# Buffering of the per-token expert weight and tie-sum tiles in the layer-0 mixture-of-experts stage

A Trainium2 kernel in Tile, reviewed for correctness before it was run.

## The reference

~~~python
import numpy as np
import jax
import jax.numpy as jnp
def _softmax(x, axis=-1):
    return jax.nn.softmax(x, axis=axis)
def _gelu(x):
    return jax.nn.gelu(x, approximate=True)
def _silu(x):
    return jax.nn.silu(x)
def _sigmoid(x):
    return jax.nn.sigmoid(x)
def _layernorm(x, axis=-1, eps=1e-05):
    m = jnp.mean(x, axis=axis, keepdims=True)
    v = jnp.var(x, axis=axis, keepdims=True)
    return (x - m) / jnp.sqrt(v + eps)
def _scatter_add(tgt, idx, src, axis=0):
    return tgt.at[idx].add(src)
def _segment_sum(src, seg, n):
    return jax.ops.segment_sum(src, seg, n)
kernel_name = 'mk_seq_preln_d2_jaxref_r8_3889a9'
def setup_inputs(seed: int=0):
    np.random.seed(seed)
    _w = jnp.asarray
    def _L0_attn_setup():
        import jax, jax.numpy as jnp
        import numpy as np
        import math
        D_MODEL = 256
        NUM_HEAD = 16
        HEAD_DIM = D_MODEL // NUM_HEAD
        def _trunc_normal(key, shape, std):
            return jax.random.truncated_normal(key, -3.0, 3.0, shape, dtype=jnp.float32) * std
        key = jax.random.key(seed)
        kx, kp, ko = jax.random.split(key, 3)
        b, s = (4, 256)
        x = jax.random.normal(kx, (b, s, D_MODEL), dtype=jnp.float32)
        sigma_p = math.sqrt(2.0 / (D_MODEL + 3 * D_MODEL))
        w_project = _trunc_normal(kp, (3 * D_MODEL, D_MODEL), sigma_p)
        sigma_o = math.sqrt(2.0 / (D_MODEL + D_MODEL))
        w_out = _trunc_normal(ko, (D_MODEL, D_MODEL), sigma_o)
        return {'x': x, 'w_project': w_project, 'w_out': w_out}
    _L0_attn_in = _L0_attn_setup()
    def _L0_ffn_setup():
        import jax, jax.numpy as jnp
        import numpy as np
        TOP_K = 2
        key = jax.random.key(seed)
        k1, k2, k3, k4, k5 = jax.random.split(key, 5)
        B, S, H, O, E = (2, 128, 256, 256, 8)
        hidden_states = jax.random.normal(k1, (B, S, H), dtype=jnp.float32)
        router_w = jax.random.normal(k2, (O * E, H), dtype=jnp.float32) * 0.02
        router_b = jnp.zeros((O * E,), dtype=jnp.float32)
        expert_w = jax.random.normal(k3, (E, O, H), dtype=jnp.float32) * 0.02
        expert_b = jnp.zeros((E, O), dtype=jnp.float32)
        return {'hidden_states': hidden_states, 'router_w': router_w, 'router_b': router_b, 'expert_w': expert_w, 'expert_b': expert_b}
    _L0_ffn_in = _L0_ffn_setup()
    def _L1_attn_setup():
        import jax, jax.numpy as jnp
        import numpy as np
        NUM_HEADS = 16
        NUM_KV_HEADS = 4
        HEAD_DIM = 128
        HIDDEN = 256
        SEQ = 256
        BATCH = 2
        Q_PER_GROUP = NUM_HEADS // NUM_KV_HEADS
        GROUP_SIZE = (Q_PER_GROUP + 2) * HEAD_DIM
        TOTAL_PROJ = NUM_KV_HEADS * GROUP_SIZE
        key = jax.random.key(seed)
        k1, k2, k3 = jax.random.split(key, 3)
        x = jax.random.normal(k1, (SEQ, BATCH, HIDDEN), dtype=jnp.float32)
        w_qkv = jax.random.normal(k2, (TOTAL_PROJ, HIDDEN), dtype=jnp.float32) * 0.02
        w_proj = jax.random.normal(k3, (HIDDEN, NUM_HEADS * HEAD_DIM), dtype=jnp.float32) * 0.02
        return {'x': x, 'w_qkv': w_qkv, 'w_proj': w_proj}
    _L1_attn_in = _L1_attn_setup()
    def _L1_ffn_setup():
        import jax, jax.numpy as jnp
        import numpy as np
        BLOCK_SIZE = 32
        HIDDEN_SIZE = 256
        MLP_DIM = 2048
        NVFP4_LUT = jnp.array([0.0, 0.5, 1.0, 1.5, 2.0, 3.0, 4.0, 6.0, 0.0, -0.5, -1.0, -1.5, -2.0, -3.0, -4.0, -6.0], dtype=jnp.float32)
        def dequant_nvfp4(W_packed, scales, block=BLOCK_SIZE):
            N = W_packed.shape[0]
            low = W_packed & 15
            high = W_packed >> 4 & 15
            idx = jnp.stack([low, high], axis=-1).reshape(N, -1)
            vals = NVFP4_LUT[idx]
            K = vals.shape[1]
            vals = vals.reshape(N, K // block, block) * scales[:, :, None]
            return vals.reshape(N, K)
        key = jax.random.key(seed)
        ks = jax.random.split(key, 7)
        x = jax.random.normal(ks[0], (4, 32, HIDDEN_SIZE), dtype=jnp.float32)
        gate_W_packed = jax.random.randint(ks[1], (MLP_DIM, HIDDEN_SIZE // 2), 0, 32, dtype=jnp.int32)
        gate_scales = jax.random.uniform(ks[2], (MLP_DIM, HIDDEN_SIZE // BLOCK_SIZE), dtype=jnp.float32) * 0.1 + 0.001
        up_W_packed = jax.random.randint(ks[3], (MLP_DIM, HIDDEN_SIZE // 2), 0, 32, dtype=jnp.int32)
        up_scales = jax.random.uniform(ks[4], (MLP_DIM, HIDDEN_SIZE // BLOCK_SIZE), dtype=jnp.float32) * 0.1 + 0.001
        down_W_packed = jax.random.randint(ks[5], (HIDDEN_SIZE, MLP_DIM // 2), 0, 32, dtype=jnp.int32)
        down_scales = jax.random.uniform(ks[6], (HIDDEN_SIZE, MLP_DIM // BLOCK_SIZE), dtype=jnp.float32) * 0.1 + 0.001
        return {'x': x, 'gate_W_packed': gate_W_packed, 'gate_scales': gate_scales, 'up_W_packed': up_W_packed, 'up_scales': up_scales, 'down_W_packed': down_W_packed, 'down_scales': down_scales}
    _L1_ffn_in = _L1_ffn_setup()
    _d = {'L0_attn_x': _L0_attn_in['x'], 'L0_attn_w_project': _L0_attn_in['w_project'], 'L0_attn_w_out': _L0_attn_in['w_out'], 'L0_ffn_router_w': _L0_ffn_in['router_w'], 'L0_ffn_router_b': _L0_ffn_in['router_b'], 'L0_ffn_expert_w': _L0_ffn_in['expert_w'], 'L0_ffn_expert_b': _L0_ffn_in['expert_b'], 'L1_attn_w_qkv': _L1_attn_in['w_qkv'], 'L1_attn_w_proj': _L1_attn_in['w_proj'], 'L1_ffn_gate_W_packed': _L1_ffn_in['gate_W_packed'], 'L1_ffn_gate_scales': _L1_ffn_in['gate_scales'], 'L1_ffn_up_W_packed': _L1_ffn_in['up_W_packed'], 'L1_ffn_up_scales': _L1_ffn_in['up_scales'], 'L1_ffn_down_W_packed': _L1_ffn_in['down_W_packed'], 'L1_ffn_down_scales': _L1_ffn_in['down_scales']}
    _x0 = _d['L0_attn_x']
    _d['L0_attn_x'] = jax.random.normal(jax.random.fold_in(jax.random.key(seed), 1), (4, 512, 256), dtype=_x0.dtype)
    del _x0
    return _d
def reference(L0_attn_x, L0_attn_w_project, L0_attn_w_out, L0_ffn_router_w, L0_ffn_router_b, L0_ffn_expert_w, L0_ffn_expert_b, L1_attn_w_qkv, L1_attn_w_proj, L1_ffn_gate_W_packed, L1_ffn_gate_scales, L1_ffn_up_W_packed, L1_ffn_up_scales, L1_ffn_down_W_packed, L1_ffn_down_scales):
    def _L0_attn_ref(x, w_project, w_out):
        import jax, jax.numpy as jnp
        import numpy as np
        import math
        D_MODEL = 256
        NUM_HEAD = 16
        HEAD_DIM = D_MODEL // NUM_HEAD
        def _trunc_normal(key, shape, std):
            return jax.random.truncated_normal(key, -3.0, 3.0, shape, dtype=jnp.float32) * std
        b, s, d = x.shape
        qkv = jnp.einsum('bsd,od->bso', x, w_project)
        qkv = qkv.reshape(b, s, 3, NUM_HEAD, HEAD_DIM)
        qkv = jnp.transpose(qkv, (2, 0, 3, 1, 4))
        q, k, v = (qkv[0], qkv[1], qkv[2])
        att = jnp.einsum('bhqd,bhkd->bhqk', q, k) / math.sqrt(HEAD_DIM)
        causal = jnp.triu(jnp.ones((s, s), dtype=bool), k=1)
        att = jnp.where(causal[None, None, :, :], jnp.float32(-1000000000.0), att)
        att = jax.nn.softmax(att, axis=-1)
        out = jnp.einsum('bhqk,bhkd->bhqd', att, v)
        out = jnp.transpose(out, (0, 2, 1, 3)).reshape(b, s, d)
        return jnp.einsum('bsd,od->bso', out, w_out)
    def _L0_ffn_ref(hidden_states, router_w, router_b, expert_w, expert_b):
        import jax, jax.numpy as jnp
        import numpy as np
        TOP_K = 2
        B, S, H = hidden_states.shape
        E, O, _ = expert_w.shape
        T = B * S
        h = hidden_states.reshape(T, H)
        logits = (h @ router_w.T + router_b).reshape(T, O, E)
        probs = jax.nn.softmax(logits.astype(jnp.float32), axis=-1)
        w, sel = jax.lax.top_k(probs, TOP_K)
        w = w / jnp.sum(w, axis=-1, keepdims=True)
        w = w.astype(h.dtype)
        t_idx = jnp.arange(T)[:, None, None]
        c = jnp.zeros((T, E), dtype=h.dtype).at[t_idx, sel].add(w)
        expert_out = jnp.einsum('th,eoh->teo', h, expert_w) + expert_b[None, :, :]
        final = jnp.einsum('te,teo->to', c, expert_out)
        return final.reshape(B, S, O)
    def _L1_attn_ref(x, w_qkv, w_proj):
        import jax, jax.numpy as jnp
        import numpy as np
        NUM_HEADS = 16
        NUM_KV_HEADS = 4
        HEAD_DIM = 128
        HIDDEN = 256
        SEQ = 256
        BATCH = 2
        Q_PER_GROUP = NUM_HEADS // NUM_KV_HEADS
        GROUP_SIZE = (Q_PER_GROUP + 2) * HEAD_DIM
        TOTAL_PROJ = NUM_KV_HEADS * GROUP_SIZE
        s, b, _ = x.shape
        qkv = jnp.einsum('sbh,ph->sbp', x, w_qkv)
        qkv = qkv.reshape(s, b, NUM_KV_HEADS, GROUP_SIZE)
        q = qkv[..., :Q_PER_GROUP * HEAD_DIM].reshape(s, b, NUM_HEADS, HEAD_DIM)
        k = qkv[..., Q_PER_GROUP * HEAD_DIM:(Q_PER_GROUP + 1) * HEAD_DIM]
        v = qkv[..., (Q_PER_GROUP + 1) * HEAD_DIM:]
        q = q.transpose(1, 2, 0, 3)
        k = jnp.repeat(k.transpose(1, 2, 0, 3), Q_PER_GROUP, axis=1)
        v = jnp.repeat(v.transpose(1, 2, 0, 3), Q_PER_GROUP, axis=1)
        scale = 1.0 / jnp.sqrt(jnp.asarray(HEAD_DIM, dtype=x.dtype))
        scores = jnp.einsum('bhsd,bhtd->bhst', q, k) * scale
        attn = jax.nn.softmax(scores, axis=-1)
        out = jnp.einsum('bhst,bhtd->bhsd', attn, v)
        out = out.transpose(2, 0, 1, 3).reshape(s, b, NUM_HEADS * HEAD_DIM)
        return jnp.einsum('sbe,he->sbh', out, w_proj)
    def _L1_ffn_ref(x, gate_W_packed, gate_scales, up_W_packed, up_scales, down_W_packed, down_scales):
        import jax, jax.numpy as jnp
        import numpy as np
        BLOCK_SIZE = 32
        HIDDEN_SIZE = 256
        MLP_DIM = 2048
        NVFP4_LUT = jnp.array([0.0, 0.5, 1.0, 1.5, 2.0, 3.0, 4.0, 6.0, 0.0, -0.5, -1.0, -1.5, -2.0, -3.0, -4.0, -6.0], dtype=jnp.float32)
        def dequant_nvfp4(W_packed, scales, block=BLOCK_SIZE):
            N = W_packed.shape[0]
            low = W_packed & 15
            high = W_packed >> 4 & 15
            idx = jnp.stack([low, high], axis=-1).reshape(N, -1)
            vals = NVFP4_LUT[idx]
            K = vals.shape[1]
            vals = vals.reshape(N, K // block, block) * scales[:, :, None]
            return vals.reshape(N, K)
        B, S, H = x.shape
        xt = x.reshape(B * S, H)
        Wg = dequant_nvfp4(gate_W_packed, gate_scales)
        Wu = dequant_nvfp4(up_W_packed, up_scales)
        Wd = dequant_nvfp4(down_W_packed, down_scales)
        gate = jnp.einsum('th,nh->tn', xt, Wg)
        up = jnp.einsum('th,nh->tn', xt, Wu)
        gelu = jnp.tanh(0.7978845608028654 * (gate + 0.044715 * gate ** 3)) * gate * 0.5 + gate * 0.5
        inter = gelu * up
        out = jnp.einsum('tn,hn->th', inter, Wd)
        return out.reshape(B, S, H)
    x = L0_attn_x
    x = x + _L0_attn_ref(_layernorm(x, axis=-1), L0_attn_w_project, L0_attn_w_out)
    x = x + _L0_ffn_ref(_layernorm(x, axis=-1), L0_ffn_router_w, L0_ffn_router_b, L0_ffn_expert_w, L0_ffn_expert_b)
    x = x + _L1_attn_ref(_layernorm(x, axis=-1), L1_attn_w_qkv, L1_attn_w_proj)
    x = x + _L1_ffn_ref(_layernorm(x, axis=-1), L1_ffn_gate_W_packed, L1_ffn_gate_scales, L1_ffn_up_W_packed, L1_ffn_up_scales, L1_ffn_down_W_packed, L1_ffn_down_scales)
    return x
_drawn_inputs = setup_inputs
def setup_inputs(seed=0):
    import zlib
    import numpy as np
    out = dict(_drawn_inputs(seed))
    spreads = {'L0_ffn_router_b': (0.0, 0.1), 'L0_ffn_expert_b': (0.0, 0.1)}
    factors = {'L1_attn_w_qkv': 8.0, 'L1_attn_w_proj': 8.0}
    for name, (base, spread) in spreads.items():
        noise = np.random.default_rng([zlib.crc32(name.encode()), seed]).standard_normal(out[name].shape)
        drawn = base * np.exp(spread * noise) if base else spread * noise
        out[name] = jnp.asarray(drawn.astype(out[name].dtype))
    for name, factor in factors.items():
        out[name] = (out[name] * factor).astype(out[name].dtype)
    return out
~~~

## The kernel before

This version read memory that it had not written, or went out of bounds:

~~~text
RuntimeError: Attempt to read data for sbuf tensor c1_4_3038 (id: 310) accessed memory that's potentially conflicting with
  - c1_2_2278 (line 300, id: 217)
~~~

Parts that the change does not touch are left out, as marked.

~~~python
from contextlib import ExitStack
import concourse.bass as bass
import concourse.tile as tile
from concourse import mybir
from concourse._compat import with_exitstack
from concourse.masks import make_identity
F32 = mybir.dt.float32
BF16 = mybir.dt.bfloat16
I32 = mybir.dt.int32
AF = mybir.ActivationFunctionType
ALU = mybir.AluOpType
AX = mybir.AxisListType
PSUM = bass.MemoryType.PSUM
P = 128
HID = 256
NS, NB = 4, 512
NT = 16
NC = 4
NBLK = 4
EPS = 1e-5
NEG = -1.0e30
NH0 = 16
NE = 8
NKV, HPK = 4, 4
SCALE1 = 1.0 / (128.0**0.5)
NJ = 8
# ... lines 27 to 45 left out
):
    nc = tc.nc
    const = ctx.enter_context(tc.tile_pool(name="const", bufs=1))
    xres = const.tile([P, NT, HID], F32, name="xres")
# ... lines 50 to 61 left out
    ident = const.tile([P, P], F32, name="ident")
    make_identity(nc, ident)
    minus_half = const.tile([P, 4], F32, name="minus_half")
    nc.vector.memset(minus_half, -0.5)
    half_t = const.tile([P, 1], F32, name="half_t")
    nc.vector.memset(half_t, 0.5)
    minus_12 = const.tile([P, 1], F32, name="minus_12")
    nc.vector.memset(minus_12, -12.0)
    last_16 = const.tile([P, 1], F32, name="last_16")
    nc.vector.tensor_scalar(last_16, ident[:, P - 1 : P], 16.0, None, ALU.mult)
    mask32 = const.tile([P, 32], F32, name="mask32")
# ... lines 73 to 75 left out
    fold8 = const.tile([P, 8], F32, name="fold8")
# ... lines 77 to 79 left out
    mask8 = const.tile([P, NS, 8], F32, name="mask8")
    nc.vector.tensor_copy(mask8, fold8.unsqueeze(1).to_broadcast([P, NS, 8]))
    dn = ctx.enter_context(ExitStack())
    ps_dn = dn.enter_context(tc.tile_pool(name="dn", bufs=2, space=PSUM))
    w_ffn0 = ctx.enter_context(ExitStack())
    wa = w_ffn0.enter_context(tc.tile_pool(name="w_ffn0", bufs=1, side="right"))
    rw = wa.tile([P, 2, NE, HID], F32, name="rw")
    ew = wa.tile([P, 2, NE, HID], F32, name="ew")
    b1 = w_ffn0.enter_context(tc.tile_pool(name="f0_1", bufs=1, side="right"))
    b2 = w_ffn0.enter_context(tc.tile_pool(name="f0_2", bufs=2, side="right"))
    b5 = w_ffn0.enter_context(tc.tile_pool(name="f0_5", bufs=8, side="right"))
# ... lines 91 to 99 left out
                return False
            engine, cost, gap, cond = self.next
            return left[engine] > 0 and slot >= self.last + gap and (cond is None or cond())
        def go(self):
            engine, cost = self.next[:2]
            self.last = slot
            self.next = next(self.gen, None)
            return engine, cost
    streams = []
    deferred = []
    def defer(emit, slots=1, last=False):
        deferred.append((slot + slots, emit, last))
    def emit_deferred(last):
        for due in [d for d in deferred if d[0] <= slot and d[2] == last]:
            deferred.remove(due)
            due[1]()
    left = {"PE": 0.0, "DVE": 0.0}
    def fill(**budget):
        nonlocal slot
        slot += 1
        emit_deferred(False)
        for engine, b in budget.items():
            left[engine] = min(left[engine], 0.0) + b
        again = True
        while again:
            again = False
            for stream in list(streams):
                while stream.ready(left):
                    engine, cost = stream.go()
                    left[engine] -= cost
                    again = True
                if stream.next is None:
                    streams.remove(stream)
        emit_deferred(True)
    normed = []
    def norm_pieces(j, pool, small, out, deinterleave=False, cond=None):
        yield need("DVE", 1.0, cond=lambda: not normed and (cond is None or cond()))
        normed.append(j)
        st = small.tile([P, 4, 6], F32, tag="ln_st", name=f"ln_st{j}")
        mv = small.tile([P, 4, 2], F32, tag="ln_mv", name=f"ln_mv{j}")
        rs = small.tile([P, 4], F32, tag="ln_rs", name=f"ln_rs{j}")
        for t in range(4):
            if t == 2:
                yield need("DVE", 1.0)
            nc.vector.bn_stats(st[:, t, :], xres[:, 4 * j + t, :])
            nc.vector.bn_aggr(mv[:, t, :], st[:, t, :])
        yield need("DVE", 0.2)
        v = small.tile([P, 4], F32, tag="rs_v", name=f"rs_v{j}")
        nc.vector.tensor_scalar(v, mv[:, :, 1], EPS, None, ALU.add)
        nc.gpsimd.tensor_tensor(rs, v, minus_half, ALU.pow)
        xn = pool.tile([P, 4, HID], F32, tag="xn", name=f"xn{j}")
        for t in range(4):
            if t % 2 == 0:
                yield need("DVE", 0.9, not t)
            src, dst = xres[:, 4 * j + t, :], xn[:, t, :]
            if deinterleave:
                src = src.rearrange("p (k two) -> p two k", two=2)
                dst = dst.rearrange("p (two k) -> p two k", two=2)
            nc.vector.tensor_scalar(
                dst, src, mv[:, t, 0:1], rs[:, t : t + 1], ALU.subtract, ALU.mult
            )
        out.append(xn)
    def layernorm(j, pool, small, deinterleave=False):
        out = []
        for _ in norm_pieces(j, pool, small, out, deinterleave):
            pass
        normed.clear()
        return out[0]
    def transposed(xn, hc, ps_pool, tag, name):
        ps = ps_pool.tile([P, 4, P], F32, tag=tag, name=name)
        for t in range(4):
            nc.tensor.transpose(ps[:, t, :], xn[:, t, hc * P : (hc + 1) * P], ident)
        return ps
    def normed_T(j, pool, small, ps_pool, tag, deinterleave=False, out_pool=None):
        xn = layernorm(j, pool, small, deinterleave)
        xT = (out_pool or pool).tile([P, 2, 512], F32, tag="xT", name=f"xT{j}")
        for hc in range(2):
            ps = transposed(xn, hc, ps_pool, tag, f"xT_ps{j}_{hc}")
            nc.scalar.copy(xT[:, hc, :], ps.rearrange("p t q -> p (t q)"))
        return xT
    def add_residual(g, ps):
        nc.vector.tensor_tensor(xres[:, g, :], xres[:, g, :], ps, ALU.add)
    xTs = {}
    def dense(ps, g, w, pair):
        xT = xTs[g // 4]
        for hc in range(2):
            nc.tensor.matmul(
                ps, lhsT=xT[:, hc, (g % 4) * P : (g % 4 + 1) * P],
                rhs=w[:, hc, 2 * pair : 2 * pair + 2, :].rearrange("p e o -> p (e o)"),
                start=hc == 0, stop=hc == 1,
            )
    loaded, folded = {}, set()
    def fold_pieces():
        for i, w in enumerate((rw, ew)):
            for c in range(4):
                yield need(
                    "DVE", 1.4, 1, cond=lambda i=i, c=c: slot >= loaded.get((i, c), slot) + 3
                )
                ps = ps_dn.tile([P, 2, HID], F32, tag="dn", name=f"fold{i}_{c}")
                nc.tensor.matmul(
                    ps.rearrange("p e o -> p (e o)"), lhsT=sel[:, 4 * i + c, :], rhs=bp,
                    start=True, stop=True,
                )
                for hc in range(2):
                    to = w[:, hc, 2 * c : 2 * c + 2]
                    nc.vector.tensor_tensor(to, to, ps, ALU.add)
                folded.add((i, c))
    logits, weights, halves = {}, {}, {}
    products_left = 8 * NT
    def hidden_pieces(b):
        out = []
        done = (4 * b - 5, 1)
        last = b == NBLK - 1
        yield from norm_pieces(b, b1, b2, out, cond=lambda: b < 2 or done in halves)
        xT = b2.tile([P, 2, 512], F32, tag="xT", name=f"xT{b}")
        for hc in range(2):
            yield need("PE", 0.5, 0 if hc else 1 + last)
            ps = transposed(out[0], hc, ps_dn, "dn", f"xT_ps{b}_{hc}")
            ps = ps.rearrange("p t q -> p (t q)")
            if hc:
                nc.scalar.activation(xT[:, hc, :], ps, AF.Identity, bias=last_16)
            else:
                nc.scalar.copy(xT[:, hc, :], ps)
        normed.clear()
        xTs[b] = xT
    def logit_pieces():
        nonlocal products_left
        for g in range(NT):
            for pair in range(4):
                yield need(
                    "PE", 1.85,
                    cond=lambda g=g, pair=pair, at=(g - 0.9 + 0.22 * pair if g > 1 else 0.0):
                    g // 4 in xTs and (0, pair) in folded and (g < 2 or g - 2 in weights) and made() >= at,
                )
                if not pair:
                    lg = b2.tile([P, NE, HID], F32, tag="lg", name=f"lg{g}")
                ps = ps_dn.tile([P, 512], F32, tag="dn", name=f"lg_ps{g}_{pair}")
                dense(ps, g, rw, pair)
                products_left -= 1
                nc.scalar.copy(
                    lg[:, 2 * pair : 2 * pair + 2, :].rearrange("p e o -> p (e o)"), ps
                )
            logits[g] = lg, slot
    def result_pieces():
        nonlocal products_left
        for h in range(NT):
            for pair in range(4):
                yield need(
                    "PE", 1.85,
                    cond=lambda h=h, pair=pair: (1, pair) in folded
                    and h in weights and weights[h][1] < slot
                    and (pair < 2 or added.get((h, 0), slot) < slot)
                    and (pair or not h or added.get((h - 1, 1), slot) < slot)
                    and (made() >= h + 1 + 0.22 * pair or not logits),
                )
                c = weights[h][0]
                if pair % 2 == 0:
                    part = b1.tile([P, 4, HID], F32, tag="part", name=f"part{h}_{pair}")
                ps = ps_dn.tile([P, 2, HID], F32, tag="dn", name=f"eo{h}_{pair}")
                dense(ps.rearrange("p e o -> p (e o)"), h, ew, pair)
                products_left -= 1
                for i in range(2):
                    e = 2 * pair + i
                    nc.scalar.mul(part[:, e % 4], ps[:, i], c[:, e : e + 1])
                if pair % 2:
                    halves[h, pair // 2] = part, slot
    steps_made = 0
    def made():
        return steps_made / 17
    def counted(pieces):
        nonlocal steps_made
        for piece in pieces:
            yield piece
            steps_made += 1
    added = {}
    def addition_pieces():
        for g in range(NT):
            for half in range(2):
                yield need(
                    "DVE", 1.55,
                    cond=lambda k=(g, half): k in halves and halves[k][1] < slot,
                )
                part = halves[g, half][0]
                tt = nc.vector.tensor_tensor
                tt(part[:, 0:2], part[:, 0:2], part[:, 2:4], ALU.add)
                tt(part[:, 0], part[:, 0], part[:, 1], ALU.add)
                tt(xres[:, g, :], xres[:, g, :], part[:, 0], ALU.add)
                added[g, half] = slot
    def weight_pieces():
        tt, stt = nc.vector.tensor_tensor, nc.vector.scalar_tensor_tensor
        lessers = []
        for g in range(NT):
            yield need("DVE", 1.25, cond=lambda: g in logits and logits[g][1] < slot)
            d = logits[g][0]
            hi4 = b1.tile([P, 4, HID], F32, tag="hi4", name=f"hi4_{g}")
            lo4 = b1.tile([P, 4, HID], F32, tag="lo4", name=f"lo4_{g}")
            m2 = b1.tile([P, HID], F32, tag="m2", name=f"m2_{g}")
            gap = b1.tile([P, HID], F32, tag="gap", name=f"gap_{g}")
            th = b1.tile([P, HID], F32, tag="th", name=f"th_{g}")
            w1 = b1.tile([P, HID], F32, tag="w1", name=f"w1_{g}")
            c1 = b2.tile([P, NE], F32, tag="c1", name=f"c1_{g}")
            sums = b2.tile([P, NE + 1], F32, tag="sums", name=f"sums_{g}")
            tt(hi4, d[:, 0:4], d[:, 4:8], ALU.max)
            yield need("DVE", 1.25)
            tt(lo4, d[:, 0:4], d[:, 4:8], ALU.min)
            yield need("DVE", 1.4)
            lo2, hi2 = lo4[:, 0:2], lo4[:, 2:4]
            tt(lo2, lo2, lo4[:, 2:4], ALU.max)
            tt(hi2, hi4[:, 0:2], hi4[:, 2:4], ALU.max)
            yield need("DVE", 1.4)
            tt(hi4[:, 0:2], hi4[:, 0:2], hi4[:, 2:4], ALU.min)
            tt(lo2, lo2, hi4[:, 0:2], ALU.max)
            yield need("DVE", 1.7)
            tt(gap, hi2[:, 0], hi2[:, 1], ALU.min)
            tt(m2, lo2[:, 0], lo2[:, 1], ALU.max)
            tt(m2, m2, gap, ALU.max)
            tt(gap, hi2[:, 0], hi2[:, 1], ALU.max)
            tt(gap, gap, m2, ALU.subtract)
            def lesser(th=th, gap=gap, w1=w1):
                nc.scalar.activation(th, gap, AF.Tanh, scale=0.5)
                nc.scalar.activation(w1, th, AF.Identity, bias=half_t, scale=0.5)
                lessers.append(th)
            defer(lesser, 2)
            for e in (0, 4):
                yield need("DVE", 1.25)
                tt(
                    d[:, e : e + 4], d[:, e : e + 4],
                    m2.unsqueeze(1).to_broadcast([P, 4, HID]), ALU.subtract,
                )
            yield need("DVE", 0.7, 1, cond=lambda: lessers)
            lessers.clear()
            owing = b5.tile([P, HID], F32, tag="owing", name=f"owing_{g}_")
            nc.vector.tensor_scalar(gap, gap, 0.0, -1.0, ALU.is_equal, ALU.mult)
            stt(owing, th, -1.0, gap, ALU.add, ALU.add)
            nc.vector.memset(sums[:, NE : NE + 1], 0.0)
            summed_up[g] = [c1, sums, 0]
            for e in range(NE):
                def sum_up(e=e, owing=owing, sums=sums, g=g):
                    spare = b2.tile([P, HID], BF16, tag="spare", name=f"spare_{g}_{e}")
                    nc.scalar.activation(
                        spare, owing, AF.Relu, scale=-1.0, accum_out=sums[:, e : e + 1]
                    )
                    summed_up[g][2] += 1
                defer(sum_up, last=slot % 2 == 1)
                yield need("DVE", 0.95, cond=lambda: len(deferred) < 6)
                junk = b2.tile([P, HID], BF16, tag="junk", name=f"junk_{g}_{e}")
                stt(junk, d[:, e], 0.0, w1, ALU.is_gt, ALU.mult, accum_out=c1[:, e : e + 1])
                if e < NE - 1:
                    less = b5.tile([P, HID], F32, tag="owing", name=f"owing_{g}_{e}")
                    stt(less, d[:, e], 0.0, owing, ALU.is_equal, ALU.add)
                    owing = less
            del logits[g]
    summed_up = {}
    def total_pieces():
        for g in range(NT):
            yield need("DVE", 0.3, cond=lambda: g in summed_up and summed_up[g][2] == NE)
            c1, sums, _ = summed_up.pop(g)
            nc.vector.tensor_tensor(sums[:, :NE], sums[:, :NE], sums[:, 1:], ALU.subtract)
            nc.vector.scalar_tensor_tensor(c1, sums[:, :NE], 0.5, c1, ALU.mult, ALU.add)
            weights[g] = c1, slot
    normed_first = []
    with ExitStack() as l0:
        w0 = l0.enter_context(tc.tile_pool(name="w_l0", bufs=1))
        a1 = l0.enter_context(tc.tile_pool(name="l0_1", bufs=1))
        a2 = l0.enter_context(tc.tile_pool(name="l0_2", bufs=2))
        a3 = l0.enter_context(tc.tile_pool(name="l0_3", bufs=3))
        ps_sc = l0.enter_context(tc.tile_pool(name="l0_sc", bufs=5, space=PSUM))
        ps_mm = l0.enter_context(tc.tile_pool(name="l0_mm", bufs=1, space=PSUM))
        wp = w0.tile([P, 2, 768], F32, name="wp")
        for hc in range(2):
            eng = nc.sync if hc else nc.scalar
            eng.dma_start(out=wp[:, hc, :], in_=w_project[hc * P : (hc + 1) * P, :])
        qk = w0.tile([P, 4, NBLK + 2, NS, P], F32, name="qk")
        maxes = [w0.tile([P, 4, 32], F32, name=f"mx{i}") for i in range(2)]
        va = w0.tile([P, NBLK * NS * NH0 * 17 + 15], F32, name="va")
        per_block = NS * NH0 * 17
        wo = w0.tile([P, 2, HID], F32, name="wo")
        def blank(j, i):
            if i == 4:
                to = va.shape[1] if j == NBLK - 1 else (j + 1) * per_block
                nc.gpsimd.memset(va[:, j * per_block : to], 1.0)
            else:
                nc.gpsimd.tensor_copy(
                    qk[:, i, j].rearrange("p s q -> p (s q)"),
                    mask32[:, i : i + 1].to_broadcast([P, 512]),
                )
        nc.vector.memset(va[:, :per_block], 1.0)
        nc.gpsimd.tensor_copy(
            qk[:, :, 0].rearrange("p g s q -> p g (s q)"),
            mask32[:, :4].unsqueeze(2).to_broadcast([P, 4, 512]),
        )
        nc.gpsimd.memset(qk[:, :, NBLK].rearrange("p g s q -> p g (s q)"), 0.0)
        ident_h = w0.tile([P, P], BF16, name="ident_h")
        nc.gpsimd.tensor_copy(ident_h, ident)
        later = w0.tile([P, P], BF16, name="later")
        nc.gpsimd.memset(later, 0.0)
        nc.gpsimd.affine_select(
            out=later, in_=later, compare_op=ALU.is_ge, fill=NEG,
            base=0, pattern=[[-1, P]], channel_multiplier=1,
        )
        bs = b1.tile([P, 2, 512], F32, tag="hi4", name="bs")
        nc.vector.memset(bs, 0.0)
        for i in range(3):
            nc.sync.dma_start(out=bs[32 * i : 32 * i + 8], in_=bias)
        rows = b1.tile([P, 12, P], BF16, tag="part", name="rows")
        sel = rows[:, :8]
        bp = rows[:, 8:].rearrange("p i q -> p (i q)")
        def blanks(xn):
            after = b2.tile([P, 1], F32, tag="rs_v", name="after")
            nc.gpsimd.tensor_copy(after, xn[:, 3, 0:1])
            for i in range(2):
                nc.gpsimd.memset(maxes[i], 0.0)
            nc.gpsimd.memset(qk[:, :, NBLK + 1].rearrange("p g s q -> p g (s q)"), 0.0)
        def split_biases():
            d = bs[0:96, 0]
            br = b1.tile([P, 512], F32, tag="lo4", name="br")[0:96]
            bh = b1.tile([P, 512], BF16, tag="th", name="bh")[0:96]
            nc.gpsimd.memset(bp, 0.0)
            nc.gpsimd.tensor_scalar(d, d, 0.0625, None, ALU.mult)
            nc.gpsimd.tensor_tensor(d, d, bs[0:96, 1], ALU.subtract)
            nc.gpsimd.tensor_copy(bh, d)
            nc.gpsimd.tensor_copy(bp[0:32], bh[0:32])
            nc.gpsimd.tensor_tensor(br, d, bh, ALU.subtract)
            nc.gpsimd.tensor_copy(bh, br)
            nc.gpsimd.tensor_copy(bp[32:64], bh[32:64])
            nc.gpsimd.tensor_tensor(br, br, bh, ALU.subtract)
            nc.gpsimd.tensor_copy(bp[64:96], br[64:96])
            for i in range(8):
                nc.gpsimd.tensor_copy(sel[:, i, :], mask32[:, i : i + 1].to_broadcast([P, P]))
        def load_pair(w, dram, n):
            e, hc = divmod(n, 2)
            tc.keep_in_program_order(
                nc.sync.dma_start(
                    out=w[:, hc, 2 * e : 2 * e + 2],
                    in_=dram[hc * P : (hc + 1) * P, 2 * e : 2 * e + 2],
                )
            )
        def project(j, xT, half, stage, i):
            at = 256 * (1 - i) + 128 * half
            ps = ps_dn.tile([P, 512], F32, tag="dn", name=f"qk_ps{j}_{half}_{i}")
            for hc in range(2):
                nc.tensor.matmul(
                    ps, lhsT=wp[:, hc, at : at + P],
                    rhs=xT[:, hc].rearrange("p s q -> p (s q)"), start=hc == 0, stop=hc == 1,
                )
            nc.scalar.copy(stage[:, i], ps)
            if i:
                to = 4 + j % 2
                for r in range(8):
                    h = 32 * (r % 4)
                    eng = nc.scalar if j == 0 and r % 2 else nc.sync
                    eng.dma_start(
                        out=qk[h + 4 : h + 20, 2 * half + r // 4, j : to + 1 : to - j].rearrange(
                            "p i s q -> p i (s q)"
                        ),
                        in_=stage[16 * r : 16 * r + 16],
                    )
        def values(j, xT, s):
            ps = ps_dn.tile([P, 2, HID], F32, tag="dn", name=f"v_ps{j}_{s}")
            for i in range(2):
                for hc in range(2):
                    nc.tensor.matmul(
                        ps[:, i], lhsT=xT[:, hc, s + i], rhs=wp[:, hc, 512:768],
                        start=hc == 0, stop=hc == 1,
                    )
            at = j * per_block
            to = va[:, at : at + per_block].rearrange("p (s h d) -> p s h d", s=NS, d=17)
            nc.scalar.copy(
                to[:, s : s + 2, :, 0:16], ps.rearrange("p s (h d) -> p s h d", d=16)
            )
        def inputs_T(j, xn, xT):
            for hc in range(2):
                yield need("PE", 0.5, 1 - hc)
                ps = transposed(xn, hc, ps_dn, "dn", f"x0_ps{j}_{hc}")
                copy = nc.vector.tensor_copy if j == 1 else nc.scalar.copy
                copy(
                    xT[:, hc].rearrange("p s (g b) -> p s g b", b=8),
                    ps.rearrange("p t q -> p (t q)").rearrange(
                        "p (g s b) -> p s g b", s=NS, b=8
                    ),
                )
            normed.clear()
        def projections(j, xT):
            if j > 1:
                for s in (0, 2):
                    yield need("PE", 1.75, 1, cond=lambda: blanked > 5 * j - 10)
                    values(j, xT, s)
            for half in range(2):
                if j or half:
                    stage = a1.tile([P, 2, 512], F32, tag="stage", name=f"stage{j}_{half}")
                else:
                    stage = unused("stage0", "p (i q) -> p i q", i=2)
                for i in range(2):
                    yield need(
                        "PE", 1.75, 0 if half or i else 1,
                        cond=lambda: j < 2 or done >= 8 * j - 12 and blanked >= 5 * j - 5,
                    )
                    project(j, xT, half, stage, i)
                if half == (not j) and j < 2:
                    for s in (0, 2):
                        yield need("PE", 1.75)
                        values(j, xT, s)
        def prepare(j):
            out = []
            yield from norm_pieces(
                j, b1, b2, out, cond=lambda: j == 2 or inputs[2].next is None
            )
            xT = a1.tile([P, 2, NS, P], F32, tag="xT0", name=f"xT0_{j}")
            yield from inputs_T(j, out[0], xT)
            yield from projections(j, xT)
        def unused(name, pattern, **sizes):
            tile = b2.tile([P, NE, HID], F32, tag="lg", name=name)
            return tile.rearrange("p e o -> p (e o)")[:, :1024].rearrange(pattern, **sizes)
        AHEAD = 400
# ... lines 514 to 518 left out
        NBT = len(batches)
# ... lines 520 to 522 left out
        def greatest(n):
            j, s, gs = batches[n]
            nk = (j + 1) * P
            tiles = [ps_sc.tile([P, 512], F32, tag="sc", name=f"s1_{n}_{h}") for h in range(4)]
# ... lines 527 to 550 left out
        def shift(n):
            j, s, gs = batches[n]
            ps = ps_mm.tile([P, P], F32, tag="mm", name=f"mxT_{n}")
# ... lines 554 to 560 left out
        def powers(n):
            j, s, gs = batches[n]
            nk, nb = (j + 1) * P, len(gs)
            tiles = [ps_sc.tile([P, 512], F32, tag="sc", name=f"s2_{n}_{h}") for h in range(4)]
# ... lines 565 to 575 left out
            for pair in range(2):
                pt = a3.tile([P, 2, 512], F32, tag="pt", name=f"pt_{n}_{pair}")
# ... lines 578 to 593 left out
        def mixed(n):
            j, s, gs = batches[n]
            nb = len(gs)
            av = ps_mm.tile([P, 4, P], F32, tag="mm", name=f"av_{n}")
# ... lines 598 to 608 left out
            if gs[0] == 0:
                avs_of[j, s] = a2.tile([P, 4, P], F32, tag="avs", name=f"avs_{j}_{s}")
            nc.scalar.copy(avs_of[j, s][:, gs[0] : gs[0] + nb], av[:, :nb])
        aTs = {}
        def divided(j, s):
            yield need("PE", 0.5, 1)
            avs = avs_of.pop((j, s))
            ps = ps_dn.tile([P, NH0, 32], F32, tag="dn", name=f"av_T{j}_{s}")
# ... lines 617 to 620 left out
            rden = a2.tile([P, NH0], F32, tag="rden", name=f"rden_{j}_{s}")
            oq = a1.tile([P, NH0, 16], F32, tag="oq", name=f"oq_{j}_{s}")
# ... lines 623 to 628 left out
            if not s:
                aTs[j] = a1.tile([P, 2, 16, NS, 8], F32, tag="aT", name=f"aT{j}")
            ps = ps_dn.tile([P, 2, P], F32, tag="dn", name=f"oq_T{j}_{s}")
# ... lines 632 to 638 left out
            for t in (0, 2):
                yield need("PE", 1.75, 1 if j or not t else 0)
                ps = ps_dn.tile([P, 2, HID], F32, tag="dn", name=f"o0_{j}_{t}")
# ... lines 642 to 656 left out
        ps = ps_mm.tile([P, 4, P], F32, tag="mm", name="idle")
# ... lines 658 to 665 left out
        for j in range(2):
            for piece in norm_pieces(j, b1, b2, both[j]):
                pass
            normed.clear()
            if not j:
                blanks(both[0][0])
                xT = a1.tile([P, 2, NS, P], F32, tag="xT0", name="xT0_0")
# ... lines 673 to 725 left out
        mixed(NBT - 1)
        streams.insert(0, Stream(norm_pieces(0, b1, b2, normed_first)))
        last = Stream(divided(*batches[NBT - 1][:2]))
        streams.insert(0, last)
        while last.next is not None:
            fill(PE=2.0, DVE=2.6)
    def dequant_pieces(pool, once, n, packed, scales, to, defer=defer):
        wi = pool.tile([P, 2, HID], I32, tag="dq_w", name=f"dq_w{n}")
        sc = pool.tile([P, 2, HID], F32, tag="dq_s", name=f"dq_s{n}")
# ... lines 735 to 738 left out
        mi = once.tile([P, 2, 2, HID], I32, tag="dq_m", name=f"dq_m{n}")
        si = once.tile([P, 2, 2, HID], I32, tag="dq_i", name=f"dq_i{n}")
        a = once.tile([P, 2, 2, HID], F32, tag="dq_a", name=f"dq_a{n}")
        over = once.tile([P, 2, 2, HID], F32, tag="dq_b", name=f"dq_b{n}")
        sign = once.tile([P, 2, 2, HID], F32, tag="dq_c", name=f"dq_c{n}")
# ... lines 744 to 769 left out
    with ExitStack() as l1:
        wb = l1.enter_context(tc.tile_pool(name="w_l1", bufs=1))
        wqkv = wb.tile([P, 2, NKV, HPK + 2, P], F32, name="wqkv")
# ... lines 773 to 781 left out
        wpj = wb.tile([P, NKV * HPK, HID], F32, name="wpj")
        nc.sync.dma_start(out=wpj, in_=w_proj.rearrange("(e p) h -> p e h", p=P))
        c1 = l1.enter_context(tc.tile_pool(name="l1_1", bufs=1))
        c2 = l1.enter_context(tc.tile_pool(name="l1_2", bufs=2))
        ps_a = l1.enter_context(tc.tile_pool(name="l1_a", bufs=4, space=PSUM))
        ps_y = l1.enter_context(tc.tile_pool(name="l1_y", bufs=1, space=PSUM))
# ... lines 788 to 795 left out
        def start_pieces(j):
            out = [] if j else normed_first
            if j:
                yield from norm_pieces(j, c1, c1, out, cond=lambda: (4 * j + 3, 1) in added)
            xT = c2.tile([P, 2, 512], F32, tag="xT", name=f"xT1_{j}")
            yield from into_T(out, xT, f"xT1_{j}")
            v = c2.tile([P, 4, NKV, P], F32, tag="v", name=f"v{j}")
            for t in range(4):
                yield need("PE", 1.75, 0 if t else 1)
                ps = ps_dn.tile([P, 512], F32, tag="dn", name=f"v1_ps{j}_{t}")
# ... lines 806 to 812 left out
        def project1(p, h):
            j, kv = divmod(p, NKV)
            xT = state[j][0]
            if not h:
                qT = c1.tile([P, HPK, 512], F32, tag="qT", name=f"qT{p}")
                kT = c1.tile([P, 512], F32, tag="kT", name=f"kT1_{p}")
                state["qk"] = qT, kT
            qT, kT = state["qk"]
            ps = ps_dn.tile([P, 512], F32, tag="dn", name=f"qk1_ps{p}_{h}")
# ... lines 822 to 827 left out
        def score(p):
            qT, kT = state.pop("qk")
            ps = ps_dn.tile([P, 4, HPK, 32], F32, tag="dn", name=f"s1_{p}")
# ... lines 831 to 838 left out
        def softmax_1(p):
            ps = state.pop("s")
            sm = c1.tile([P, 16, 32], F32, tag="sm", name=f"sm{p}")
# ... lines 842 to 845 left out
            sc = c1.tile([P, 16, 4], F32, tag="sc", name=f"sc{p}")
# ... lines 847 to 850 left out
            mx = c1.tile([P, 16], F32, tag="mx", name=f"mx1_{p}")
            ex = c1.tile([P, 16, 4], F32, tag="ex", name=f"ex{p}")
# ... lines 853 to 860 left out
        def softmax_2(p):
# ... lines 862 to 867 left out
            full = c1.tile([P, 16, NS, 8], F32, tag="full", name=f"full{p}")
# ... lines 869 to 873 left out
            pT = c1.tile([P, 4, HPK, 32], F32, tag="pT", name=f"pT{p}")
# ... lines 875 to 878 left out
        def mix(p):
            j, kv = divmod(p, NKV)
            v, pT = state[j][1], state.pop("p")
            avs = [
                ps_a.tile([P, 4, HPK, 32], F32, tag="a", name=f"a_{p}_{c}") for c in range(NC)
# ... lines 884 to 890 left out
            oT = c2.tile([P, HPK, 512], F32, tag="oT", name=f"oT{p}")
# ... lines 892 to 897 left out
        def output(p, t):
            j, kv = divmod(p, NKV)
            ys = state[j][2]
            if not kv and t % 2 == 0:
                ys.append(ps_y.tile([P, 2, HID], F32, tag=f"y{t // 2}", name=f"o1_{j}_{t}"))
# ... lines 903 to 914 left out
        def first_pieces(xT):
            out = []
            yield from norm_pieces(0, c1, c1, out, deinterleave=True)
            yield from into_T(out, xT, "xT2_0")
        def weight_in_pieces(dq, dq1):
# ... lines 920 to 929 left out
        def first_products():
            for w in range(2):
                ps = ps_dn.tile([P, 512], F32, tag="dn", name=f"gu_first{w}")
                gate_up(ps, w, x_first, 0, 0)
                firsts.append(ps)
        NP = NBLK * NKV
# ... lines 936 to 939 left out
        LAST = 2 * NKV
# ... lines 941 to 943 left out
        for p in range(-1, NP):
# ... lines 945 to 947 left out
            if (NT - 1, 1) in added and not freed:
                freed = True
                w_ffn0.close()
                wc = ctx.enter_context(tc.tile_pool(name="w_ffn1", bufs=1, side="right"))
                wgu = wc.tile([P, 2, 2, NJ, 2 * P], F32, name="wgu")
                x_first = wc.tile([P, 2, 512], F32, name="x_first")
                dq = l1.enter_context(tc.tile_pool(name="l1_dq", bufs=2))
                dq1 = l1.enter_context(tc.tile_pool(name="l1_dq1", bufs=1))
# ... lines 956 to 995 left out
    with ExitStack() as f1:
        wd_p = f1.enter_context(tc.tile_pool(name="f1_w", bufs=1))
        d2 = f1.enter_context(tc.tile_pool(name="f1_2", bufs=2))
        d1 = f1.enter_context(tc.tile_pool(name="f1_1", bufs=1))
        d3 = f1.enter_context(tc.tile_pool(name="f1_3", bufs=3))
        ps_gu = f1.enter_context(tc.tile_pool(name="f1_gu", bufs=2, space=PSUM))
        ps_o = f1.enter_context(tc.tile_pool(name="f1_o", bufs=2, space=PSUM))
        wd = wd_p.tile([P, NJ, 2, HID], F32, name="wd")
        def inner(j):
            xT = normed_T(j, d2, d2, ps_dn, "dn", deinterleave=True) if j else x_first
            it = d2.tile([P, NJ, 2, 512], F32, tag="it", name=f"it{j}")
            for jj in range(NJ):
                for par in range(2):
# ... lines 1009 to 1012 left out
                    else:
                        gp = ps_gu.tile([P, 512], F32, tag="g", name=f"g_{n}")
                        up = ps_gu.tile([P, 512], F32, tag="u", name=f"u_{n}")
                        gate_up(gp, 0, xT, jj, par)
                        gate_up(up, 1, xT, jj, par)
                    sq = d3.tile([P, 512], F32, tag="sq", name=f"sq_{n}")
                    th = d3.tile([P, 512], F32, tag="th", name=f"th_{n}")
# ... lines 1020 to 1039 left out
        def down(j, it):
            for t in range(4):
                ps = ps_o.tile([P, HID], F32, tag="o", name=f"y_{j}_{t}")
# ... lines 1043 to 1058 left out
def kernel(**inputs):
# ... lines 1060 to 1066 left out
    laid = {
# ... lines 1068 to 1070 left out
        "w_out": a["L0_attn_w_out"].T,
        "router_w": a["L0_ffn_router_w"].reshape(HID, NE, HID).transpose(2, 1, 0),
        "bias": np.stack(
            [
                np.concatenate([of_router.reshape(HID, NE).T, of_experts]).reshape(8, 512)
                for of_router, of_experts in (
                    (a["L0_ffn_router_b"], a["L0_ffn_expert_b"]),
# ... lines 1078 to 1094 left out
    for name, m in laid.items():
        m = np.ascontiguousarray(m)
        arrays[f"in_{name}"] = m
        args.append(
            nc.dram_tensor(
# ... lines 1100 to 1102 left out
    args.append(nc.dram_tensor("out_0", (P, NT, HID), F32, kind="ExternalOutput").ap())
# ... lines 1104 to 1109 left out
~~~

## The change

For each of the 16 token tiles, the layer-0 router stage collects eight top-1 expert sums in `c1` and the second-choice sums in `sums`. A separate stream, `total_pieces`, then combines them into the weights that `result_pieces` uses. The change takes both tiles from the eight-slot pool `b5` instead of the two-slot pool `b2`. Consecutive token tiles then no longer share a slot with a tile two steps back, while VectorE, ScalarE and the total stream run at different distances from each other.

~~~diff
--- before.py
+++ after.py
@@ -296,10 +296,10 @@
             m2 = b1.tile([P, HID], F32, tag="m2", name=f"m2_{g}")
             gap = b1.tile([P, HID], F32, tag="gap", name=f"gap_{g}")
             th = b1.tile([P, HID], F32, tag="th", name=f"th_{g}")
             w1 = b1.tile([P, HID], F32, tag="w1", name=f"w1_{g}")
-            c1 = b2.tile([P, NE], F32, tag="c1", name=f"c1_{g}")
-            sums = b2.tile([P, NE + 1], F32, tag="sums", name=f"sums_{g}")
+            c1 = b5.tile([P, NE], F32, tag="c1", name=f"c1_{g}")
+            sums = b5.tile([P, NE + 1], F32, tag="sums", name=f"sums_{g}")
             tt(hi4, d[:, 0:4], d[:, 4:8], ALU.max)
             yield need("DVE", 1.25)
             tt(lo4, d[:, 0:4], d[:, 4:8], ALU.min)
             yield need("DVE", 1.4)
~~~

## The check

The check is the build for the chip, then a run in the instruction-level simulator with its race detector on. The run must end, and the outputs must be finite and agree with the reference within bounds. The ways it can end:

A. it passes
B. a data race: two accesses to the same memory (SBUF, PSUM or DRAM) that nothing orders, a PSUM bank conflict among them
C. a semaphore race: a wait that different increments can meet, or an increment or clear that is not ordered with a wait and can change what the wait sees
D. deadlock or hang: instructions wait on each other for ever, whether the build finds the cycle, the simulator stops, or the run times out
E. NaN or inf turns up in an output or on the way
F. wrong values: finite, but they differ from the reference by more than the check allows
G. a read of memory that was never written or still holds another tile's data, or an access out of bounds
H. the build refuses the kernel: no space, an operand or instruction that the hardware rules do not allow, or a check of the builder such as low-precision accumulation
I. the chip stops the program with an error

## The review, before the run

**Least trusted: `total_pieces` against the last comparison of `weight_pieces`.** Column `c1[:, e]` is written by `stt(junk, d[:, e], 0.0, w1, ..., accum_out=c1[:, e : e + 1])`. The total reads all eight columns in `scalar_tensor_tensor(c1, sums[:, :NE], 0.5, c1, ...)`. Its only gate is `summed_up[g][2] == NE`, which counts the ScalarE closures `sum_up`, not the VectorE writes of `c1`.

In iteration e, `defer(sum_up, ...)` runs before `yield need("DVE", 0.95, ...)`, and the `c1` write follows that yield. `go()` advances the generator to its next yield. So emitting the e=6 work in slot s also queues `sum_up(7)` for slot s+1, with the e=7 write still pending.

A VectorE budget of 2.6 admits three pieces of 0.95 (2.6, 1.65, 0.7, then -0.25). Piece 7 can therefore miss slot s. If s is even, `last` is False and `emit_deferred(False)` raises the count to 8 at the start of slot s+1, before any stream runs. A total stream placed ahead of the weight stream then goes first. The `len(deferred) < 6` condition can also hold the weight stream back. The list order is in omitted lines, but nothing visible forbids the inversion.

Tile's dependency tracking cannot repair this. It preserves the order in which the code issues accesses, so the later e=7 write is merely ordered after the total's read.

**Fit with the earlier message.** A read of `c1_4` found bytes of `c1_2`, the previous holder of that slot among two. If all eight columns had been written, the bytes would belong to `c1_4`. Ordinary slot pressure would give a wait or a deadlock instead. That g=2 and g=3 raised no such message suits an inversion that depends on slot parity and budget.

**Effect of the change.** Neither `fill` nor any visible condition consults a pool, so the emission order is unchanged and tile 4 still inverts. With eight slots, `c1_0` to `c1_7` take fresh ones. The right-side pools open at the start and nothing earlier used that area. Column 7 of `c1_4` is therefore never-written memory, which the simulator fills with NaN. The total computes `0.5*sums + NaN`.

The late e=7 write would then overwrite column 7 without the second-choice term, so the value would be wrong even if the NaN went unnoticed. For g >= 8 an inversion would again read an older tile's bytes.

**`sums`.** Column 8 is memset before any `sum_up` is queued, and columns 0 to 7 are counted before the total. This is safe.

**Lifetimes of `c1` and `sums`.** Scalar reads in `result_pieces` follow `weights[g]` by at least one slot. Slot release waits for every accessor, and more slots only loosen those waits. No new race or deadlock arises.

**`owing`.** It has its own tag, so the new tags in `b5` do not take its eight slots.

**Space.** The growth per partition is 6×32 B for `c1` plus 6×64 B for `sums`, which is 576 B. Visible layer-0 allocations come to about 17,312 (const), 88,640 (right side) and 106,176 (left side), or 212,128 B. The Trainium skill's SBUF page gives about 208 KiB usable. The new total of about 212,704 B fits with under 300 B to spare, so a build refusal is a real but smaller risk.

**PSUM.** The change touches no PSUM tile, bank or accumulation flag.

**Shapes and dtypes.** `[P, NE]` and `[P, NE + 1]` in F32 are unchanged.

**Semaphores.** Tile generates all of them, and the change adds none by hand.

The main uncertainty is how the never-written column is reported: as a NaN on the way, or as an invalid read.

Chances: A 7%, B 2%, C 1%, D 2%, E 51%, F 6%, G 22%, H 8%, I 1%.

Forecast: E

## The result

The version read memory that it had not written, or went out of bounds.

~~~text
RuntimeError: Attempt to read data for sbuf tensor c1_4_3038 (id: 310) accessed memory that's partially uninitialized
~~~

## The repair

A later version passed the same check. Against the failing version:

~~~diff
--- before.py
+++ after.py
@@ -346,19 +346,19 @@
                 stt(junk, d[:, e], 0.0, w1, ALU.is_gt, ALU.mult, accum_out=c1[:, e : e + 1])
                 if e < NE - 1:
                     less = b5.tile([P, HID], F32, tag="owing", name=f"owing_{g}_{e}")
                     stt(less, d[:, e], 0.0, owing, ALU.is_equal, ALU.add)
                     owing = less
             del logits[g]
     summed_up = {}
     def total_pieces():
         for g in range(NT):
-            yield need("DVE", 0.3, cond=lambda: g in summed_up and summed_up[g][2] == NE)
+            yield need("DVE", 0.3, cond=lambda: g in summed_up and g not in logits and summed_up[g][2] == NE)
             c1, sums, _ = summed_up.pop(g)
             nc.vector.tensor_tensor(sums[:, :NE], sums[:, :NE], sums[:, 1:], ALU.subtract)
             nc.vector.scalar_tensor_tensor(c1, sums[:, :NE], 0.5, c1, ALU.mult, ALU.add)
             weights[g] = c1, slot
     normed_first = []
     with ExitStack() as l0:
         w0 = l0.enter_context(tc.tile_pool(name="w_l0", bufs=1))
         a1 = l0.enter_context(tc.tile_pool(name="l0_1", bufs=1))
         a2 = l0.enter_context(tc.tile_pool(name="l0_2", bufs=2))
~~~

## Why

**The fault.** `total_pieces` may start on a tile before the last column of that tile's `c1` has been issued. Its gate, `summed_up[g][2] == NE`, counts the `sum_up` closures. Those run on ScalarE and fill `sums`. Column e of `c1` is written by another instruction, `stt(junk, d[:, e], 0.0, w1, ALU.is_gt, ALU.mult, accum_out=c1[:, e : e + 1])`, which the gate does not count.

**The order of events.**

1. In iteration e of `weight_pieces`, `defer(sum_up, ...)` comes first, then `yield need("DVE", 0.95, ...)`, then the `c1` write.
2. `go()` runs the generator on to its next yield. The step that writes column 6 therefore also queues the eighth `sum_up`, and it stops with column 7 unwritten.
3. If that step falls in an even slot, the closure has `last` False. `emit_deferred(False)` at the head of the next `fill` runs it before any stream is asked. The count becomes 8.
4. If the total stream is served before the weight stream takes its next step, it emits `scalar_tensor_tensor(c1, sums[:, :NE], 0.5, c1, ...)`, which reads all eight columns.

Only column 7 can be missing, because the eighth closure is queued right after the column 6 write. That fits the word in "memory that's partially uninitialized". Tile keeps the order in which accesses are traced, so it cannot move the later write ahead of this read.

**Why the change only altered the message.** With two slots, `c1_4` took the slot of `c1_2`, and the missing column held that tile's bytes. This gave "potentially conflicting with" and the name `c1_2_2278`. With eight slots `c1_4` gets fresh memory, and the same column was never written. Both messages name `c1_4_3038`, id 310, which fits an emission order that the change left alone.

**The repair.** It changes one condition, adding `g not in logits`. `del logits[g]` stands after the loop over e and runs in the same `go()` that issues the column 7 write. `g in summed_up` is set only while `logits[g]` exists, so the new test cannot be true too early. The total's read now follows every `c1` write in code order, and Tile orders the two by its tracking. This cures the fault. The passing run supports that, since nothing else in the diff changed.

The move to `b5` did not cure the fault by itself, and the passing version keeps it. Whether the repaired condition would also pass with `c1` and `sums` in `b2` is not run.

**Not settled.** Neither message names the reading instruction. The `total_pieces` read follows from the code and from the repair. The order of `streams` and most `fill` budgets are in omitted lines, so why tile 4 was the first to be caught cannot be counted out.

## On a chip

Probably yes, though not run: by the code, the total would combine whatever bytes lay in column 7, and the late `accum_out` write would then replace that result with the first-choice sum alone, dropping the second-choice term for expert 7 in that tile. Nothing shown says that the chip refuses such an SBUF read, so the likely harm is a wrong expert weight without an error; whether it would exceed the bounds is not settled.

## The review in hindsight

The review found the cause, including the column, the gate and the unchanged order: "tile 4 still inverts" and "Column 7 of `c1_4` is therefore never-written memory". It forecast E and gave G 22%.

The wrong step was the next one: "The total computes `0.5*sums + NaN`". It assumed that the simulator would let the read through and that the NaN would be the first thing noticed. The earlier message already showed the simulator judging this same tile at the moment of the read ("Attempt to read data for sbuf tensor c1_4_3038"), before any arithmetic used the bytes. The same access, with the foreign bytes replaced by unwritten ones, is most simply expected to stop at the same place. The review saw this as its "main uncertainty" and came down on the wrong side.

Its concern about space did not come true: the kernel was built and reached the simulator.

## What to carry to other kernels

When a read is reported to touch another tile's bytes, check first that every part of the tile being read has been written by then. Adding slots to such a tile can turn the report into one of unwritten memory, as it did here. Where a readiness test counts one engine's work, list every buffer that the consumer reads and check that the test covers each buffer's last write. In generator code, note what runs before and after each `yield`: work queued before it can be emitted while the instruction after it has yet to be traced.
